# Host-side relayout of the expert gate/up weights, with the load, split and residual code that consumes them

A Trainium2 kernel in raw Bass, reviewed for correctness before it was run.

## The reference

~~~python
import numpy as np
import jax
import jax.numpy as jnp
def _softmax(x, axis=-1):
    return jax.nn.softmax(x, axis=axis)
def _gelu(x):
    return jax.nn.gelu(x, approximate=True)
def _silu(x):
    return jax.nn.silu(x)
def _sigmoid(x):
    return jax.nn.sigmoid(x)
def _layernorm(x, axis=-1, eps=1e-05):
    m = jnp.mean(x, axis=axis, keepdims=True)
    v = jnp.var(x, axis=axis, keepdims=True)
    return (x - m) / jnp.sqrt(v + eps)
def _scatter_add(tgt, idx, src, axis=0):
    return tgt.at[idx].add(src)
def _segment_sum(src, seg, n):
    return jax.ops.segment_sum(src, seg, n)
kernel_name = 'mk_decoder_preln_d1_seqx_r4_ada215'
def setup_inputs(seed: int=0):
    np.random.seed(seed)
    _w = jnp.asarray
    def _rec_inputs():
        import jax
        import jax.numpy as jnp
        _rk = jax.random.key(seed)
        x = -0.000125 + 0.9999 * jax.random.normal(jax.random.fold_in(_rk, 1), (4, 512, 512), jnp.float32)
        _lenS = 512 - jax.random.randint(jax.random.fold_in(_rk, 7), (4,), 0, max(1, 512 // 4) + 1, jnp.int32)
        _lenS2 = 64 - jax.random.randint(jax.random.fold_in(_rk, 8), (4,), 0, max(1, 64 // 4) + 1, jnp.int32)
        _ctx_2048P = jax.random.normal(jax.random.fold_in(_rk, 11), (4, 16, 512), jnp.float32)
        _ctx_2048c = jax.random.dirichlet(jax.random.fold_in(_rk, 511), 0.3 * jnp.ones((16,), jnp.float32), (4, 64))
        _ctx_2048t = jnp.einsum('bsk,bkd->bsd', _ctx_2048c, _ctx_2048P)
        _ctx_2048t = _ctx_2048t * jax.lax.rsqrt(jnp.mean(jnp.square(_ctx_2048t)) + 1e-12) * 0.953939
        ctx_2048 = -0.000514642 + 1.00011 * (_ctx_2048t + 0.3 * jax.random.normal(jax.random.fold_in(_rk, 611), (4, 64, 512), jnp.float32))
        _validS = jnp.arange(512)[None, :] < _lenS[:, None]
        _validS2 = jnp.arange(64)[None, :] < _lenS2[:, None]
        _causal = jnp.tril(jnp.ones((512, 512), dtype=bool))
        mask_BxS2_bk0 = jnp.logical_not(jnp.broadcast_to(_validS2[:, :], (4, 64)))
        return (x, ctx_2048, mask_BxS2_bk0)
    x, ctx_2048, mask_BxS2_bk0 = _rec_inputs()
    def _L0_attn_setup():
        import jax, jax.numpy as jnp
        import numpy as np
        HQ, HKV, HD = (32, 8, 64)
        G = HQ // HKV
        SCALE = HD ** (-0.5)
        def _rope(x, offset=0):
            B, L, H, hd = x.shape
            inv = 1.0 / 10000.0 ** (jnp.arange(0, hd, 2, dtype=jnp.float32) / hd)
            pos = jnp.arange(offset, offset + L, dtype=jnp.float32)
            f = pos[:, None] * inv[None, :]
            c = jnp.cos(f)[None, :, None, :]
            s = jnp.sin(f)[None, :, None, :]
            x1, x2 = (x[..., 0::2], x[..., 1::2])
            out = jnp.stack([x1 * c - x2 * s, x1 * s + x2 * c], axis=-1)
            return out.reshape(x.shape)
        key = jax.random.key(seed)
        ks = jax.random.split(key, 5)
        B, L, D = (2, 512, 512)
        w = 0.02
        return {'x': jax.random.normal(ks[0], (B, L, D), dtype=jnp.float32), 'Wq': jax.random.normal(ks[1], (HQ * HD, D), dtype=jnp.float32) * w, 'Wk': jax.random.normal(ks[2], (HKV * HD, D), dtype=jnp.float32) * w, 'Wv': jax.random.normal(ks[3], (HKV * HD, D), dtype=jnp.float32) * w, 'Wo': jax.random.normal(ks[4], (D, HQ * HD), dtype=jnp.float32) * w}
    _L0_attn_all = _L0_attn_setup()
    _L0_attn_in = {k: v for k, v in _L0_attn_all.items() if k in ('Wq', 'Wk', 'Wv', 'Wo')}
    del _L0_attn_all
    def _L0_xattn_setup():
        import jax, jax.numpy as jnp
        import numpy as np
        key = jax.random.key(seed)
        k1, k2, k3 = jax.random.split(key, 3)
        B, S, D, M = (8, 512, 512, 128)
        hidden_states = jax.random.normal(k1, (B, S, D), dtype=jnp.float32)
        memory_tokens = jax.random.normal(k2, (B, M, D), dtype=jnp.float32)
        memory_mask = jax.random.randint(k3, (B, M), 0, 2).astype(jnp.bool_)
        return {'hidden_states': hidden_states, 'memory_tokens': memory_tokens, 'memory_mask': memory_mask}
    _L0_xattn_all = _L0_xattn_setup()
    _L0_xattn_in = {k: v for k, v in _L0_xattn_all.items() if k in ()}
    del _L0_xattn_all
    def _L0_ffn_setup():
        import jax, jax.numpy as jnp
        import numpy as np
        ALPHA = 1.702
        LIMIT = 7.0
        TOP_K = 2
        E, H, I = (8, 512, 512)
        B, S = (2, 512)
        key = jax.random.key(seed)
        ks = jax.random.split(key, 7)
        return {'hidden_states': jax.random.normal(ks[0], (B, S, H), dtype=jnp.float32), 'router_weight': jax.random.normal(ks[1], (E, H), dtype=jnp.float32) * 0.02, 'router_bias': jax.random.normal(ks[2], (E,), dtype=jnp.float32) * 0.02, 'gate_up_proj': jax.random.normal(ks[3], (E, H, 2 * I), dtype=jnp.float32) * 0.02, 'gate_up_proj_bias': jax.random.normal(ks[4], (E, 2 * I), dtype=jnp.float32) * 0.02, 'down_proj': jax.random.normal(ks[5], (E, I, H), dtype=jnp.float32) * 0.02, 'down_proj_bias': jax.random.normal(ks[6], (E, H), dtype=jnp.float32) * 0.02}
    _L0_ffn_all = _L0_ffn_setup()
    _L0_ffn_in = {k: v for k, v in _L0_ffn_all.items() if k in ('router_weight', 'router_bias', 'gate_up_proj', 'gate_up_proj_bias', 'down_proj', 'down_proj_bias')}
    del _L0_ffn_all
    return {'x': x, 'ctx_2048': ctx_2048, 'mask_BxS2_bk0': mask_BxS2_bk0, 'L0_attn_Wq': _L0_attn_in['Wq'], 'L0_attn_Wk': _L0_attn_in['Wk'], 'L0_attn_Wv': _L0_attn_in['Wv'], 'L0_attn_Wo': _L0_attn_in['Wo'], 'L0_ffn_router_weight': _L0_ffn_in['router_weight'], 'L0_ffn_router_bias': _L0_ffn_in['router_bias'], 'L0_ffn_gate_up_proj': _L0_ffn_in['gate_up_proj'], 'L0_ffn_gate_up_proj_bias': _L0_ffn_in['gate_up_proj_bias'], 'L0_ffn_down_proj': _L0_ffn_in['down_proj'], 'L0_ffn_down_proj_bias': _L0_ffn_in['down_proj_bias']}
def reference(x, ctx_2048, mask_BxS2_bk0, L0_attn_Wq, L0_attn_Wk, L0_attn_Wv, L0_attn_Wo, L0_ffn_router_weight, L0_ffn_router_bias, L0_ffn_gate_up_proj, L0_ffn_gate_up_proj_bias, L0_ffn_down_proj, L0_ffn_down_proj_bias):
    import jax
    import jax.numpy as jnp
    def _L0_attn_ref(x, Wq, Wk, Wv, Wo):
        import jax, jax.numpy as jnp
        import numpy as np
        HQ, HKV, HD = (32, 8, 64)
        G = HQ // HKV
        SCALE = HD ** (-0.5)
        def _rope(x, offset=0):
            B, L, H, hd = x.shape
            inv = 1.0 / 10000.0 ** (jnp.arange(0, hd, 2, dtype=jnp.float32) / hd)
            pos = jnp.arange(offset, offset + L, dtype=jnp.float32)
            f = pos[:, None] * inv[None, :]
            c = jnp.cos(f)[None, :, None, :]
            s = jnp.sin(f)[None, :, None, :]
            x1, x2 = (x[..., 0::2], x[..., 1::2])
            out = jnp.stack([x1 * c - x2 * s, x1 * s + x2 * c], axis=-1)
            return out.reshape(x.shape)
        B, L, D = x.shape
        q = (x @ Wq.T).reshape(B, L, HQ, HD)
        k = (x @ Wk.T).reshape(B, L, HKV, HD)
        v = (x @ Wv.T).reshape(B, L, HKV, HD)
        q = _rope(q)
        k = _rope(k)
        qh = q.transpose(0, 2, 1, 3).reshape(B, HKV, G, L, HD)
        kh = k.transpose(0, 2, 1, 3)
        vh = v.transpose(0, 2, 1, 3)
        attn = jnp.einsum('bkgqd,bkld->bkgql', qh, kh) * SCALE
        causal = jnp.arange(L)[:, None] >= jnp.arange(L)[None, :]
        attn = jnp.where(causal[None, None, None], attn, -jnp.inf)
        p = jax.nn.softmax(attn, axis=-1)
        out = jnp.einsum('bkgql,bkld->bkgqd', p, vh)
        out = out.reshape(B, HQ, L, HD).transpose(0, 2, 1, 3).reshape(B, L, HQ * HD)
        return out @ Wo.T
    def _L0_xattn_ref(hidden_states, memory_tokens, memory_mask):
        import jax, jax.numpy as jnp
        import numpy as np
        B, S, D = hidden_states.shape
        scale = 1.0 / jnp.sqrt(jnp.asarray(D, hidden_states.dtype))
        scores = jnp.einsum('bsd,bmd->bsm', hidden_states, memory_tokens) * scale
        neg_inf = jnp.asarray(-1e+30, scores.dtype)
        scores = jnp.where(memory_mask[:, None, :], scores, neg_inf)
        attn = jax.nn.softmax(scores, axis=-1)
        readout = jnp.einsum('bsm,bmd->bsd', attn, memory_tokens)
        valid_b = jnp.any(memory_mask, axis=-1)
        out = jnp.where(valid_b[:, None, None], readout, jnp.zeros_like(readout))
        return out
    def _L0_ffn_ref(hidden_states, router_weight, router_bias, gate_up_proj, gate_up_proj_bias, down_proj, down_proj_bias):
        import jax, jax.numpy as jnp
        import numpy as np
        ALPHA = 1.702
        LIMIT = 7.0
        TOP_K = 2
        E, H, I = (8, 512, 512)
        B, S = (2, 512)
        bsz, seq_len, hidden = hidden_states.shape
        h = hidden_states.reshape(-1, hidden)
        T = h.shape[0]
        logits = h @ router_weight.T + router_bias
        top_vals, top_idx = jax.lax.top_k(logits, TOP_K)
        top_w = jax.nn.softmax(top_vals, axis=-1)
        scores = jnp.zeros_like(logits).at[jnp.arange(T)[:, None], top_idx].set(top_w)
        gate_up = jnp.einsum('th,ehj->etj', h, gate_up_proj) + gate_up_proj_bias[:, None, :]
        gate = gate_up[..., ::2]
        up = gate_up[..., 1::2]
        gate = jnp.minimum(gate, LIMIT)
        up = jnp.clip(up, -LIMIT, LIMIT)
        glu = gate * jax.nn.sigmoid(gate * ALPHA)
        act = (up + 1.0) * glu
        expert_out = jnp.einsum('eti,eih->eth', act, down_proj) + down_proj_bias[:, None, :]
        out = jnp.einsum('te,eth->th', scores, expert_out)
        return out.reshape(bsz, seq_len, hidden)
    x = x + _L0_attn_ref(_layernorm(x, axis=-1), L0_attn_Wq, L0_attn_Wk, L0_attn_Wv, L0_attn_Wo)
    x = x + _L0_xattn_ref(_layernorm(x, axis=-1), ctx_2048, mask_BxS2_bk0)
    x = x + _L0_ffn_ref(_layernorm(x, axis=-1), L0_ffn_router_weight, L0_ffn_router_bias, L0_ffn_gate_up_proj, L0_ffn_gate_up_proj_bias, L0_ffn_down_proj, L0_ffn_down_proj_bias)
    return x
_drawn_inputs = setup_inputs
def setup_inputs(seed=0):
    import zlib
    import numpy as np
    out = dict(_drawn_inputs(seed))
    spreads = {}
    factors = {'L0_attn_Wq': 5.91,
     'L0_attn_Wk': 5.687,
     'L0_ffn_router_bias': 4.413,
     'L0_ffn_gate_up_proj_bias': 8.0,
     'L0_ffn_down_proj_bias': 4.883}
    for name, (base, spread) in spreads.items():
        noise = np.random.default_rng([zlib.crc32(name.encode()), seed]).standard_normal(out[name].shape)
        drawn = base * np.exp(spread * noise) if base else spread * noise
        out[name] = jnp.asarray(drawn.astype(out[name].dtype))
    for name, factor in factors.items():
        out[name] = (out[name] * factor).astype(out[name].dtype)
    return out
~~~

## The kernel before

This version passed the check below.

Parts that the change does not touch are left out, as marked.

~~~python
from contextlib import ExitStack
import numpy as np
import concourse.bass as bass
from concourse import mybir
F32 = mybir.dt.float32
F32R = mybir.dt.float32r
U32 = mybir.dt.uint32
U8 = mybir.dt.uint8
ALU = mybir.AluOpType
ACT = mybir.ActivationFunctionType
AX = mybir.AxisListType
P = 128
B, L, D = 4, 512, 512
T = B * L
TT = T // P
DC = D // P
HQ, HKV, HD = 32, 8, 64
G = HQ // HKV
QB = L // P
MEM = 64
E, I = 8, 512
IB = I // P
EPS = 1e-5
NEG = -3.0e38
MASKED = -1e30
M_SCALE = float(np.float32(1.0) / np.sqrt(np.float32(D)))
ALPHA, LIMIT = 1.702, 7.0
GROUPS = HKV
HEADS = B * G
PASSES = ((0, 0), (0, 1), (1, 0))
P_AT = [0, P, 3 * P, 6 * P]
P_LEN = 10 * P
PT_ZERO = 4 * P
PT_AT = [0, 5 * P, 9 * P, 8 * P]
PT_LEN = 12 * P
UNITS = [[(0, 0), (0, 1), (0, 2), (0, 3)], [(1, 1), (1, 2), (1, 3), (3, 3)], [(2, 2), (2, 3)]]
UNIT_PT = [0, PT_AT[1], PT_AT[2]]
# ... lines 38 to 54 left out
def ln_norm(nc, pool, s, pre, t, src, dst, var_eps, half, rstd):
    k = t % 2
    pool.wait_ge(s[pre + "eps_done"], 2 * t + 2)
    nc.gpsimd.tensor_tensor(rstd[:, k:k + 1], var_eps[:, k, 0:1], half[:, :], ALU.pow).then_inc(s[pre + "rstd_done"], 1)
    pool.wait_ge(s[pre + "rstd_done"], t + 1)
    nc.gpsimd.tensor_scalar(dst, src, var_eps[:, k, 1:2], rstd[:, k:k + 1], ALU.add, ALU.mult).then_inc(s[pre + "norm_done"], 1)
def decoder_layer(nc, x, ctx, ctx_cols, mem_mask, wqkv, wo_rows, router_cols, router_b, gu_w, gu_b, down_w, down_b,
                  cos_t, sin_t, causal_t, ident_t, iota_t, out):
    stack = ExitStack()
    with stack:
        def sb(name, shape, dt=F32):
            return stack.enter_context(nc.sbuf_tensor(name, shape, dt))
        def sem(name):
            return stack.enter_context(nc.semaphore(name))
# ... lines 69 to 76 left out
        bank = [stack.enter_context(nc.psum_tensor(f"bank{i}", [P, 512], F32)) for i in range(8)]
# ... lines 78 to 80 left out
        def sa(name, shape, dt=F32):
            return attn.enter_context(nc.sbuf_tensor(name, shape, dt))
# ... lines 83 to 106 left out
        S_BANK, T_BANK, O_BANK, PJ_BANK, WO_BANK = bank[0:3], bank[3:5], bank[5], bank[6], bank[7]
# ... lines 108 to 117 left out
        def pe_ln(pe, t):
            pe.wait_ge(s["norm_done"], t + 1)
            wait(pe, s["ln_lo"], t - 3)
            for c in range(DC):
                last = nc.tensor.transpose(bank[t % 4][:, c * P:(c + 1) * P], ln_out[:, t % 2, c * P:(c + 1) * P], ident[:, :])
            last.then_inc(s["lnt_done"], 1)
        def pe_proj(pe, b, r):
            first = True
            for c in range(DC):
                for sp, mp in PASSES:
                    last = nc.tensor.matmul(PJ_BANK[:, :], w1[sp][:, c, r * P:(r + 1) * P], xn[mp][:, c, b * L:(b + 1) * L],
                                            start=first, stop=(c == DC - 1 and (sp, mp) == PASSES[-1]))
                    first = False
            last.then_inc(s["proj_done"], 1)
# ... lines 132 to 161 left out
            for j in range(QB):
                for a in range(2):
                    if j == 3:
                        rhs = pt[hb][a][:, PT_ZERO:PT_ZERO + 8 * P].rearrange("p (z c) -> p z c", z=2)[:, :, 0:P]
                        dst = O_BANK[:, 2 * P:4 * P].rearrange("p (z c) -> p z c", z=2)
                    else:
                        rhs = pt[hb][a][:, PT_AT[j]:PT_AT[j] + (QB - j) * P]
                        dst = O_BANK[:, j * P:4 * P]
                    last = nc.tensor.matmul(dst, v_st[:, vb, j, :], rhs, start=(j == 0 and a == 0), stop=(j == QB - 1 and a == 1))
            last.then_inc(s["pv_done"], 1)
        def pe_wo(pe, m, mb, t, dst=None):
            pe.wait_ge(s["o_lo_done"], 2 * m + 2)
            if dst is None:
                dst = WO_BANK
                wait(pe, s["wo_out_done"], 4 * m + t)
            first = True
            for k in range(2):
                for sp, mp in PASSES:
                    last = nc.tensor.matmul(dst[:, :], o_st[sp][:, 2 * mb + k, t * P:(t + 1) * P], w2[mp][:, k, :],
                                            start=first, stop=(k == 1 and (sp, mp) == PASSES[-1]))
                    first = False
            last.then_inc(s["wo_done"], 1)
        def pe_group(pe, g):
            for c in range(HEADS):
                b, h = divmod(c, G)
                n, m = HEADS * g + c, B * g + b
                begun = not (isinstance(g, int) and g == 0 and c == 0)
                more = not (isinstance(g, int) and g == GROUPS - 1 and c == HEADS - 1)
                next_batch = not (isinstance(g, int) and g == GROUPS - 1 and b == B - 1)
                last_batch = not (isinstance(g, int) and g == 0 and b == 0)
                next_group = not (isinstance(g, int) and g == GROUPS - 1)
                batch_before_last = not (isinstance(g, int) and g == 0 and b < 2)
                if begun:
                    pe_ptrans(pe, n - 1, (c + 1) % 2, 2)
                if more:
                    pe_scores(pe, n + 1, m if h < G - 1 else m + 1, (h + 1) % G, (b + (h == G - 1)) % 2)
                if h < 3 and b == 3 and next_batch:
                    pe.wait_ge(s["w1_lo_done"], 3 * g + 4 + h)
                if h == 0 and next_batch:
                    pe.wait_ge(s["v_lo_done"], m + 1)
                    pe_proj(pe, (b + 1) % B, 2)
                if h == 1 and next_batch:
                    pe.wait_ge(s["rope_in"], 3 * m + 4)
                    pe.wait_ge(s["vt_done"], m + 2)
                    pe_proj(pe, (b + 1) % B, 0)
                if h == 2 and next_batch:
                    pe.wait_ge(s["rope_in"], 3 * m + 5)
                    pe_proj(pe, (b + 1) % B, 1)
                if h == 3 and next_batch:
                    pe.wait_ge(s["rope_in"], 3 * m + 6)
                    pe_vt(pe, m + 1)
                if h == 3 and last_batch:
                    pe_wo(pe, m - 1, (b - 1) % 2, 2)
                pe_ptrans(pe, n, c % 2, 0)
                pe_ptrans(pe, n, c % 2, 1)
                if begun:
                    pe_pv(pe, n - 1, m if h else m - 1, (c + 1) % 2, (b if h else b + 1) % 2)
                if h in (1, 2) and last_batch:
                    if h == 1 and b == 1:
                        pe.wait_ge(s["w2_lo_done"], 2 * g + 2)
                    pe_wo(pe, m - 1, (b - 1) % 2, h - 1)
                if h == 0 and batch_before_last:
                    pe_wo(pe, m - 2, b % 2, 3)
        def act_split(dst, src, sem_):
            nc.scalar.activation(dst, src, ACT.Copy).then_inc(sem_, 1)
        def act_exp(act, n, hb):
# ... lines 228 to 232 left out
        def act_rope(act, m, r, mb):
            act.wait_ge(s["rope_sum"], 3 * m + r + 1)
            if r == 0:
                wait(act, s["scores_done"], 12 * m - 12)
                act_split(k_hi[0:HD, mb, :], rope[0:HD, mb, :], s["rope_hi"])
                act_split(k_hi[HD:P, mb, :], rope[0:HD, mb, :], s["rope_hi"])
            else:
                wait(act, s["scores_done"], 12 * m - 12 + 6 * r)
                act_split(q_st[0:HD, 2 * r - 2, :], rope[0:HD, (mb + r) % 2, :], s["rope_hi"])
                act_split(q_st[HD:P, 2 * r - 1, :], rope[HD:P, (mb + r) % 2, :], s["rope_hi"])
        def act_vt(act, m, r_sem_value):
            act.wait_ge(s["proj_done"], r_sem_value)
            wait(act, s["v_tr"], m)
            act_split(v_t[:, :], PJ_BANK[HD:P, :], s["vt_done"])
        def act_v(act, m, vb):
            act.wait_ge(s["v_tr"], m + 1)
            wait(act, s["pv_done"], 4 * m - 4)
            act_split(v_st[:, vb, :, 0:HD], PJ_BANK[:, 0:QB * HD].rearrange("p (j d) -> p j d", j=QB), s["v_hi_done"])
        def act_w1(act, g, r):
            act.wait_ge(s["w1_in"], 16 * g + 16)
            wait(act, s["proj_done"], 12 * g - (1, 0, 2)[r])
            act_split(w1[0][:, :, r * P:(r + 1) * P], w1_raw[:, :, r * P:(r + 1) * P], s["w1_hi_done"])
        def act_w2(act, g):
            act.wait_ge(s["w2_in"], 16 * g + 16)
            wait(act, s["wo_done"], 16 * g)
            for k in range(2):
                act_split(w2[0][:, k, :], w2_raw[:, k, :], s["w2_hi_done"])
        def act_pt(act, n, hb, u):
            act.wait_ge(s["ptrans_done"], 3 * n + u + 1)
            if u == 0:
                wait(act, s["pv_done"], n - 1)
            w = P * len(UNITS[u])
            act_split(pt[hb][0][:, UNIT_PT[u]:UNIT_PT[u] + w], T_BANK[u % 2][:, 0:w], s["pt_hi_done"])
        def act_opart(act, n):
            act.wait_ge(s["pv_done"], n + 1)
            wait(act, s["oadd_done"], n)
            act_split(o_part[:, :], O_BANK[HD:P, :], s["opart_done"])
        def act_o(act, n, m, k):
            act.wait_ge(s["oadd_done"], n + 1)
            wait(act, s["wo_done"], 4 * m - 4)
            act_split(o_st[0][:, k, :], o_f[:, :], s["o_hi_done"])
        def act_wo(act, m, t, src=WO_BANK):
            act.wait_ge(s["wo_done"], 4 * m + t + 1)
            wait(act, s["woacc_done"], 4 * m + t - 3)
            nc.scalar.activation(wo_out[:, t, :], src[:, :], ACT.Copy).then_inc(s["wo_out_done"], 1)
        def act_group(act, g):
            for c in range(HEADS):
                b, h = divmod(c, G)
                n, m = HEADS * g + c, B * g + b
                begun = not (isinstance(g, int) and g == 0 and c == 0)
                more = not (isinstance(g, int) and g == GROUPS - 1 and c == HEADS - 1)
                last_batch = not (isinstance(g, int) and g == 0 and b == 0)
                next_batch = not (isinstance(g, int) and g == GROUPS - 1 and b == B - 1)
                if begun:
# ... lines 287 to 313 left out
        def dve_lo(dst, src, hi, sem_):
            nc.vector.tensor_tensor(dst, src, hi.bitcast(F32), ALU.subtract).then_inc(sem_, 1)
        def dve_masked(dve, n, hb):
            wait(dve, s["ptrans_done"], 3 * n - 3)
# ... lines 318 to 340 left out
        def dve_q_lo(dve, m, r, mb):
            dve.wait_ge(s["rope_hi"], 6 * m + 2 * r + 2)
            a, c = 2 * r - 2, 2 * r - 1
            nc.vector.tensor_tensor(q_st[HD:P, a, :], rope[0:HD, (mb + r) % 2, :], q_st[0:HD, a, :].bitcast(F32), ALU.subtract)
            nc.vector.tensor_tensor(q_st[0:HD, c, :], rope[HD:P, (mb + r) % 2, :], q_st[HD:P, c, :].bitcast(F32), ALU.subtract).then_inc(s["q_lo_done"], 1)
        def dve_v(dve, m, vb):
            dve.wait_ge(s["v_hi_done"], m + 1)
            dve_lo(v_st[:, vb, :, HD:P], PJ_BANK[:, 0:QB * HD].rearrange("p (j d) -> p j d", j=QB), v_st[:, vb, :, 0:HD], s["v_lo_done"])
        def w1_lo(vec, eng, g, r):
            eng.wait_ge(s["w1_hi_done"], 3 * g + (2, 3, 1)[r])
            vec.tensor_tensor(w1[1][:, :, r * P:(r + 1) * P], w1_raw[:, :, r * P:(r + 1) * P],
                              w1[0][:, :, r * P:(r + 1) * P].bitcast(F32), ALU.subtract).then_inc(s["w1_lo_done"], 1)
        def dve_w2(dve, g):
            for k in range(2):
# ... lines 355 to 397 left out
        def pool_rope(pool, m, r, mb):
            pool.wait_ge(s["rope_in"], 3 * m + r + 1)
            rows = HD if r == 0 else P
            nc.gpsimd.tensor_tensor(rot[0:rows, :], rot[0:rows, :], sin[0:rows, :], ALU.mult).then_inc(s["rot_sin"], 1)
            pool.wait_ge(s["rot_sin"], 3 * m + r + 1)
            nc.gpsimd.tensor_tensor(rope[0:rows, (mb + r) % 2, :], rope[0:rows, (mb + r) % 2, :], rot[0:rows, :], ALU.add).then_inc(s["rope_sum"], 1)
        def pool_norm(pool, n, hb):
            pool.wait_ge(s["recip_done"], n + 1)
            settled(pool)
            for i in (3, 2, 1, 0):
                row = probs[:, hb, P_AT[i]:P_AT[i] + (i + 1) * P]
                nc.gpsimd.tensor_scalar(row, row, row_inv[:, hb, i:i + 1], 0.0, ALU.mult, ALU.add).then_inc(s["pnorm_done"], 1)
        def pool_k_lo(pool, m, mb):
            pool.wait_ge(s["rope_hi"], 6 * m + 2)
            wait(pool, s["pnorm_done"], 16 * m - 8)
            wait(pool, s["woacc_done"], 4 * m - 8)
            for half_ in range(2):
                nc.gpsimd.tensor_tensor(k_lo[half_ * HD:(half_ + 1) * HD, mb, :], rope[0:HD, mb, :], k_hi[0:HD, mb, :].bitcast(F32),
                                        ALU.subtract).then_inc(s["k_lo_done"], 1)
            pool.wait_ge(s["k_lo_done"], 2 * m + 2)
        def pool_woacc(pool, m, b, t):
            pool.wait_ge(s["wo_out_done"], 4 * m + t + 1)
            tile = x_res[:, b * QB + t, :]
            nc.gpsimd.tensor_tensor(tile, wo_out[:, t, :], tile, ALU.add).then_inc(s["woacc_done"], 1)
        def pool_group(pool, g):
            for c in range(HEADS):
# ... lines 424 to 439 left out
        def sp_w1(sp, g):
            wait(sp, s["w1_lo_done"], 3 * g)
            if not isinstance(g, int):
                settled(sp)
            sp.dma_start(w1_raw[:, :, :], wqkv[bass.ds(g * P, P), :, :]).then_inc(s["w1_in"], 16)
        def sp_w2(sp, g):
            wait(sp, s["w2_lo_done"], 2 * g)
            if not isinstance(g, int):
                settled(sp)
            sp.dma_start(w2_raw[:, :, :], wo_rows[bass.ds(g * P, P), :, :]).then_inc(s["w2_in"], 16)
        with nc.Block() as block:
            @block.sync
# ... lines 452 to 527 left out
            def _(dve):
# ... lines 529 to 563 left out
                dve_o(dve, HEADS * GROUPS // 2 - 1, 3)
            @block.gpsimd
            def _(pool):
                nc.gpsimd.memset(half[:, :], -0.5).then_inc(s["half_done"], 1)
                pool.wait_ge(s["half_done"], 1)
                for t in range(TT):
# ... lines 570 to 589 left out
        def st(name, shape, dt=F32):
            return stack.enter_context(nc.sbuf_tensor(name, shape, dt))
        ctx_raw = st("ctx_raw", [P, B, D])
        ctx_hi = st("ctx_hi", [P, B, D], F32R)
        ctx_lo = st("ctx_lo", [P, B, D], F32R)
        ctx_t = st("ctx_t", [P, B, DC, MEM])
        mask_u8 = st("mask_u8", [P, B * MEM], U8)
        mask_f = st("mask_f", [P, B, MEM])
        mask_add = st("mask_add", [P, B, MEM])
        valid = st("valid", [P, B])
        ln_t = st("ln_t", [P, 2, D])
        ln_h = st("ln_h", [P, 2, D])
        xt = st("xt", [P, DC, P])
        mv_h = st("mv_h", [P, 2, 2])
        var_eps_h = st("var_eps_h", [P, 2, 2])
        rstd_h = st("rstd_h", [P, 2])
        stats_h = st("stats_h", [P, 2, 6])
        m_sc = st("m_sc", [P, 2, MEM])
        m_neg = st("m_neg", [P, 2, 3])
        m_inv = st("m_inv", [P, 2, 2])
        a_st = st("a_st", [P, P], F32R)
        rw_raw = st("rw_raw", [P, DC, E])
        rw_t = st("rw_t", [P, DC, 2 * E], F32R)
        rb = st("rb", [P, E])
        iota = st("iota", [P, E])
        logits = st("logits", [P, 2, E])
        top = st("top", [P, 8])
        top_at = st("top_at", [P, 8], U32)
        top_f = st("top_f", [P, 2])
        gate2 = st("gate2", [P, 6])
        pick = st("pick", [P, 2, E])
        share = st("share", [P, TT, E])
        share_e = st("share_e", [P, TT, 1])
        share_parts = st("share_parts", [P, 2, P])
        share_t = st("share_t", [P, P], F32R)
        bias_rows = st("bias_rows", [P, D])
        down_bias = st("down_bias", [P, D], F32R)
        bias_out = st("bias_out", [P, 2, D])
        gu_raw = st("gu_raw", [P, 2, DC, 2 * P])
        dn_raw = st("dn_raw", [P, 2, D])
        bias_raw = st("bias_raw", [P, 2, 2])
        gu = [st("gu_hi", [P, 2, DC, 2, P], F32R), st("gu_lo", [P, 2, DC, 2, P], F32R)]
        dn = [st("dn_hi", [P, 2, D], F32R), st("dn_lo", [P, 2, D], F32R)]
        bias = st("bias", [P, 2, 2])
        gate = st("gate", [P, 2, L])
        up = st("up", [P, 2, L])
        sig = st("sig", [P, 2, L])
        act_st = [st("act_hi", [P, 2, L], F32R), st("act_lo", [P, 2, L], F32R)]
        names2 = []
        for pre in ("m_", "h_"):
            names2 += [pre + e for e in ("stat_done", "aggr_done", "eps_done", "rstd_done", "norm_done")]
        names2 += ["mem_in", "mask_in", "rw_in", "small_in", "bd_in", "ctx_hi_done", "ctx_lo_done", "ctx_t_in",
                   "mask_f_done", "mask_tab", "rw_hi_done", "rw_lo_done",
                   "mt_tr", "mt_done", "msc_done", "m1", "m3", "mexp_done", "msum_inv", "m_inv_done", "at_tr", "at_hi", "at_lo",
                   "read_done", "x_mem", "ht_tr", "ht_hi", "ht_lo", "log_done", "l1", "l2", "top_done", "topi_done", "diff_done",
                   "gexp_done", "g1", "g2", "g3", "topf_done", "p1", "share_done", "st_tr", "st_done", "bias_mm", "x_bias",
                   "share_e_done", "parts_zero", "parts_done", "bias_hi_done", "bias_lo_done", "bias_out_done",
                   "gu_in0", "gu_in1", "gu_hi_done", "gu_lo_done", "dn_hi_done", "dn_lo_done", "bias_done", "gu_mm", "gate_done", "up_done",
                   "sig_done", "glu_done", "act_done", "ah_done", "al_done", "dn_mm", "x_moe", "out_done"]
        z = {name: sem("z_" + name) for name in names2}
        STEPS = IB * B
        M_TR, M_SC, A_TR, A_OUT, H_TR, H_LOG, S_TR, S_OUT = bank
        def pe_m_trans(pe, t):
            pe.wait_ge(z["m_norm_done"], t + 1)
            wait(pe, z["mt_done"], t)
            for c in range(DC):
                last = nc.tensor.transpose(M_TR[:, c * P:(c + 1) * P], ln_t[:, t % 2, c * P:(c + 1) * P], ident[:, :])
            last.then_inc(z["mt_tr"], 1)
        def pe_m_scores(pe, t):
# ... lines 659 to 661 left out
            wait(pe, z["m1"], t)
            for c in range(DC):
                last = nc.tensor.matmul(M_SC[:, 0:MEM], xt[:, c, :], ctx_t[:, t // QB, c, :], start=(c == 0), stop=(c == DC - 1))
            last.then_inc(z["msc_done"], 1)
        def pe_a_trans(pe, t):
# ... lines 667 to 676 left out
        def pe_h_trans(pe, t):
            pe.wait_ge(z["h_norm_done"], t + 1)
            wait(pe, z["ht_lo"], t)
            for c in range(DC):
                last = nc.tensor.transpose(H_TR[:, c * P:(c + 1) * P], ln_h[:, t % 2, c * P:(c + 1) * P], ident[:, :])
            last.then_inc(z["ht_tr"], 1)
        def pe_logits(pe, t):
# ... lines 684 to 687 left out
            for a in range(2):
                for c in range(DC):
                    last = nc.tensor.matmul(H_LOG[:, 0:2 * E], xn[a][:, c, t * P:(t + 1) * P], rw_t[:, c, :],
                                            start=(a == 0 and c == 0), stop=(a == 1 and c == DC - 1))
            last.then_inc(z["log_done"], 1)
        def pe_s_trans(pe, t):
# ... lines 694 to 702 left out
        def act_ctx(act, b):
            act.wait_ge(z["mem_in"], 32)
            act_split(ctx_hi[:, b, :], ctx_raw[:, b, :], z["ctx_hi_done"])
        def pool_ctx(pool, b):
            pool.wait_ge(z["ctx_hi_done"], b + 1)
            nc.gpsimd.tensor_tensor(ctx_lo[:, b, :], ctx_raw[:, b, :], ctx_hi[:, b, :].bitcast(F32), ALU.subtract).then_inc(z["ctx_lo_done"], 1)
        def act_mt(act, t):
            act.wait_ge(z["mt_tr"], t + 1)
            wait(act, z["msc_done"], t)
            nc.scalar.activation(xt[:, :, :], M_TR[:, :].rearrange("p (c n) -> p c n", c=DC), ACT.Copy).then_inc(z["mt_done"], 1)
        def act_m_exp(act, t):
            act.wait_ge(z["m3"], t + 1)
            k = t % 2
            nc.scalar.activation(m_sc[:, k, :], m_sc[:, k, :], ACT.Exp, bias=m_neg[:, k, 1:2], accum_out=m_neg[:, k, 2:3]).then_inc(z["mexp_done"], 1)
        def act_at(act, t):
            act.wait_ge(z["at_tr"], t + 1)
            wait(act, z["read_done"], t)
            act_split(a_st[0:MEM, :], A_TR[0:MEM, 0:P], z["at_hi"])
        def act_ht(act, t):
            act.wait_ge(z["ht_tr"], t + 1)
# ... lines 723 to 734 left out
        def dve_scores_and_top(dve, tm, th):
# ... lines 736 to 754 left out
            if h:
                dve.wait_ge(z["top_done"], th + 1)
                nc.vector.tensor_tensor(gate2[:, 0:1], top[:, 1:2], top[:, 0:1], ALU.subtract).then_inc(z["diff_done"], 1)
                nc.vector.max_index(top_at[:, :], top[:, :], logits[:, 1, :]).then_inc(z["topi_done"], 1)
        def dve_sum_and_shares(dve, tm, th):
# ... lines 760 to 785 left out
        def dve_at(dve, t):
            dve.wait_ge(z["at_hi"], t + 1)
            nc.vector.tensor_tensor(a_st[MEM:P, :], A_TR[0:MEM, 0:P], a_st[0:MEM, :].bitcast(F32), ALU.subtract).then_inc(z["at_lo"], 1)
        def dve_ht(dve, t):
            dve.wait_ge(z["ht_hi"], t + 1)
            dve_lo(xn[1][:, :, t * P:(t + 1) * P], H_TR[:, :].rearrange("p (c n) -> p c n", c=DC), xn[0][:, :, t * P:(t + 1) * P], z["ht_lo"])
        def dve_x_mem(dve, t):
            dve.wait_ge(z["read_done"], t + 1)
            dve.wait_ge(z["m_inv_done"], t + 1)
            nc.vector.scalar_tensor_tensor(out=x_res[:, t, :], in0=A_OUT[:, :], scalar=m_inv[:, t % 2, 1:2], in1=x_res[:, t, :],
                                           op0=ALU.mult, op1=ALU.add).then_inc(z["x_mem"], 1)
        def pool_parts(pool, t):
            k = t % 2
            if t == 0:
                pool.wait_ge(z["parts_zero"], 2)
            pool.wait_ge(z["share_done"], t + 1)
            wait(pool, z["st_tr"], t - 1)
            for at in (0, 2 * 32):
                nc.gpsimd.tensor_scalar(share_parts[:, k, at:at + E].bitcast(F32R), share[:, t, :], 1.0, 0.0, ALU.mult, ALU.add).then_inc(z["parts_done"], 1)
            pool.wait_ge(z["parts_done"], 3 * t + 2)
            nc.gpsimd.tensor_tensor(share_parts[:, k, 32:32 + E], share[:, t, :], share_parts[:, k, 0:E], ALU.subtract).then_inc(z["parts_done"], 1)
        def pool_bias(pool, t):
            pool.wait_ge(z["bias_out_done"], t + 1)
            nc.gpsimd.tensor_tensor(x_res[:, t, :], bias_out[:, t % 2, :], x_res[:, t, :], ALU.add).then_inc(z["x_bias"], 1)
        M_AT, EXP_AT, READ_AT, ADD_AT, H_AT, TOP_AT, S_AT, B_AT = range(1, 9)
        ROUNDS = TT + B_AT
        def on(step, k, t_of):
            if 0 <= k - t_of < TT:
                step(k - t_of)
        def sp_weights(sp, e, ib):
            k, u = ib % 2, IB * e + ib
            wait(sp, z["gu_lo_done"], u - 1)
            wait(sp, z["gu_hi_done"], u - 1)
            wait(sp, z["dn_lo_done"], u - 1)
            wait(sp, z["bias_done"], 2 * u - 2)
            if not isinstance(e, int):
                settled(sp)
            gu_rows = gu_w.rearrange("e h j -> (e h) j")[bass.ds(e * D, D), 2 * P * ib:2 * P * (ib + 1)]
            sp.dma_start(gu_raw[:, k, :, :], gu_rows.rearrange("(c p) j -> p c j", p=P)).then_inc(z[f"gu_in{k}"], 16)
            sp.dma_start(dn_raw[:, k, :], down_w.rearrange("e i h -> (e i) h")[bass.ds(e * I + ib * P, P), :]).then_inc(z[f"gu_in{k}"], 16)
            sp.dma_start(bias_raw[:, k, :], gu_b.rearrange("e (q s) -> (e q) s", s=2)[bass.ds(e * I + ib * P, P), :]).then_inc(z[f"gu_in{k}"], 16)
        def raw_in(ib, e):
            return 96 * e + 48 * (ib // 2) + 48
        def act_weights(act, e, ib):
            k, u = ib % 2, IB * e + ib
            act.wait_ge(z[f"gu_in{k}"], raw_in(ib, e))
            wait(act, z["dn_mm"], 4 * B * (u - 1))
            act_split(gu[0][:, k, :, :, :].rearrange("p c s i -> p c i s"), gu_raw[:, k, :, :].rearrange("p c (i s) -> p c i s", s=2), z["gu_hi_done"])
            act_split(dn[0][:, k, :], dn_raw[:, k, :], z["dn_hi_done"])
        def pool_weights(pool, e, ib):
            k, u = ib % 2, IB * e + ib
            pool.wait_ge(z[f"gu_in{k}"], raw_in(ib, e))
            pool.wait_ge(z["gu_hi_done"], u + 1)
            nc.gpsimd.tensor_tensor(gu[1][:, k, :, :, :].rearrange("p c s i -> p c i s"), gu_raw[:, k, :, :].rearrange("p c (i s) -> p c i s", s=2),
                                    gu[0][:, k, :, :, :].rearrange("p c s i -> p c i s").bitcast(F32), ALU.subtract).then_inc(z["gu_lo_done"], 1)
            pool.wait_ge(z["dn_hi_done"], u + 1)
            nc.gpsimd.tensor_tensor(dn[1][:, k, :], dn_raw[:, k, :], dn[0][:, k, :].bitcast(F32), ALU.subtract).then_inc(z["dn_lo_done"], 1)
        def dve_bias(dve, e, ib):
            k, u = ib % 2, IB * e + ib
            dve.wait_ge(z[f"gu_in{k}"], raw_in(ib, e))
            wait(dve, z["up_done"], B * (u - 1))
            nc.vector.tensor_scalar(bias[:, k, 0:1], bias_raw[:, k, 0:1], 0.0, None, ALU.add).then_inc(z["bias_done"], 1)
            nc.vector.tensor_scalar(bias[:, k, 1:2], bias_raw[:, k, 1:2], 1.0, None, ALU.add).then_inc(z["bias_done"], 1)
        def pe_gu(pe, e, st_, sides=(0, 1)):
            ib, b = divmod(st_, B)
            k, i = ib % 2, STEPS * e + st_
            pe.wait_ge(z["gu_lo_done"], IB * e + ib + 1)
            wait(pe, z["up_done"], i - 1)
            for side in sides:
                first = True
                for c in range(DC):
                    for sp_, mp in PASSES:
                        last = nc.tensor.matmul(bank[2 * (st_ % 2) + side][:, :], gu[sp_][:, k, c, side, :], xn[mp][:, c, b * L:(b + 1) * L],
                                                start=first, stop=(c == DC - 1 and (sp_, mp) == PASSES[-1]))
                        first = False
                last.then_inc(z["gu_mm"], 1)
        def pe_dn(pe, e, st_):
            ib = st_ // B
            k, i = ib % 2, STEPS * e + st_
            pe.wait_ge(z["al_done"], i + 1)
            pe.wait_ge(z["dn_lo_done"], IB * e + ib + 1)
            for t in range(QB):
                wait(pe, z["x_moe"], QB * i - QB + t + 1)
                for sp_, mp in PASSES:
                    last = nc.tensor.matmul(bank[4 + t][:, :], act_st[sp_][:, st_ % 2, t * P:(t + 1) * P], dn[mp][:, k, :],
                                            start=((sp_, mp) == PASSES[0]), stop=((sp_, mp) == PASSES[-1]))
                last.then_inc(z["dn_mm"], 1)
        def dve_gu(dve, e, st_):
            ib = st_ // B
            k, i, w = ib % 2, STEPS * e + st_, st_ % 2
            dve.wait_ge(z["bias_done"], 2 * (IB * e + ib) + 2)
            dve.wait_ge(z["gu_mm"], 2 * i + 1)
            nc.vector.tensor_scalar(gate[:, w, :], bank[2 * w][:, :], bias[:, k, 0:1], LIMIT, ALU.add, ALU.min).then_inc(z["gate_done"], 1)
# ... lines 879 to 905 left out
        def act_hi(act, e, st_):
            i, w = STEPS * e + st_, st_ % 2
            act.wait_ge(z["act_done"], i + 1)
            wait(act, z["dn_mm"], QB * (i - 1))
            act_split(act_st[0][:, w, :], up[:, w, :], z["ah_done"])
        def act_step(act, e, st_):
            act_sigmoid(act, e, st_)
            act_hi(act, e, st_)
        def next_unit(e, ib):
            return (e, ib + 1) if ib + 1 < IB else (e + 1, 0)
        def pe_expert(pe, e, final):
            for st_ in range(STEPS):
                if st_ + 1 < STEPS and (st_ or not isinstance(e, int) or e):
                    pe_gu(pe, e, st_ + 1)
                elif st_ + 1 == STEPS and not final:
                    pe_gu(pe, e + 1, 0)
                pe_dn(pe, e, st_)
        def act_expert(act, e, final):
            for st_ in range(STEPS):
                if st_ + 1 < STEPS:
                    act_step(act, e, st_ + 1)
                elif not final:
                    act_step(act, e + 1, 0)
                if st_ % B == 1 and not (final and st_ // B == IB - 1):
                    act_weights(act, *next_unit(e, st_ // B))
        def dve_expert(dve, e, final):
# ... lines 932 to 955 left out
        with nc.Block() as block:
# ... lines 957 to 1007 left out
            def _(act):
                for k in range(ROUNDS + 1):
                    on(lambda t: act_bias_out(act, t), k, B_AT)
                    on(lambda t: act_mt(act, t), k, M_AT)
                    if k == M_AT:
                        act_ctx(act, 0)
                        act.wait_ge(z["rw_in"], 16)
                        act_split(rw_t[:, :, 0:E], rw_raw[:, :, :], z["rw_hi_done"])
                    on(lambda t: act_at(act, t), k, READ_AT)
                    on(lambda t: act_ht(act, t), k, H_AT)
# ... lines 1018 to 1022 left out
                    if k == H_AT:
                        act.wait_ge(z["bd_in"], 48)
                        act_split(down_bias[:, :], bias_rows[:, :], z["bias_hi_done"])
                    if k == TT:
                        act_weights(act, 0, 0)
# ... lines 1028 to 1036 left out
            def _(dve):
                def tile_in(k, t_of):
                    return k - t_of if 0 <= k - t_of < TT else None
                for k in range(ROUNDS):
# ... lines 1041 to 1062 left out
                    if k == TOP_AT:
                        dve.wait_ge(z["bias_hi_done"], 1)
                        nc.vector.tensor_tensor(down_bias[2 * 32:P, :], bias_rows[2 * 32:P, :], down_bias[2 * 32:P, :].bitcast(F32), ALU.subtract).then_inc(z["bias_lo_done"], 1)
                    if k == ROUNDS - 3:
                        dve_bias(dve, 0, 0)
# ... lines 1068 to 1073 left out
                dve.wait_ge(z["x_bias"], TT)
                dve_expert(dve, 0, False)
                with dve.Fori(1, E - 1) as e:
                    dve_expert(dve, e, False)
                dve_expert(dve, E - 1, True)
            @block.gpsimd
            def _(pool):
                nc.gpsimd.memset(bias_rows[:, :], 0.0).then_inc(z["parts_zero"], 1)
                nc.gpsimd.memset(share_parts[:, :, :], 0.0).then_inc(z["parts_zero"], 1)
                for k in range(ROUNDS + 1):
                    if k < TT:
                        wait(pool, z["mt_tr"], k - 1)
                        ln_norm(nc, pool, z, "m_", k, x_res[:, k, :], ln_t[:, k % 2, :], var_eps, half, rstd)
                    t = k - ADD_AT
                    if 0 <= t < TT:
                        wait(pool, z["ht_tr"], t - 1)
                        ln_norm(nc, pool, z, "h_", t, x_res[:, t, :], ln_h[:, t % 2, :], var_eps_h, half, rstd_h)
                    if M_AT <= k < M_AT + B:
                        pool_ctx(pool, k - M_AT)
                    on(lambda t: pool_parts(pool, t), k, TOP_AT)
                    on(lambda t: pool_bias(pool, t), k, B_AT)
                    if k == TT:
                        pool_weights(pool, 0, 0)
                pool_expert(pool, 0, False)
                with pool.Fori(1, E - 1) as e:
                    pool_expert(pool, e, False)
                pool_expert(pool, E - 1, True)
def _laid_out(inputs):
    x, ctx = inputs["x"], inputs["ctx_2048"]
    wq, wk, wv, wo = (inputs[f"L0_attn_W{n}"] for n in "qkvo")
    router = inputs["L0_ffn_router_weight"]
    by_group = np.concatenate([w.reshape(GROUPS, -1, D) for w in (wq, wk, wv)], axis=1)
    return {
        "x": x,
        "ctx": ctx,
        "ctx_cols": ctx.reshape(B, MEM, DC, P).transpose(3, 0, 2, 1),
        "mask": inputs["mask_BxS2_bk0"],
        "wqkv": by_group.reshape(GROUPS, 3 * P, DC, P).transpose(0, 3, 2, 1).reshape(GROUPS * P, DC, 3 * P),
        "wo_rows": wo.reshape(D, GROUPS, 2, P).transpose(1, 3, 2, 0).reshape(GROUPS * P, 2, D),
        "router_cols": router.reshape(E, DC, P).transpose(2, 1, 0),
        "router_bias": inputs["L0_ffn_router_bias"],
        "gate_up": inputs["L0_ffn_gate_up_proj"],
        "gate_up_bias": inputs["L0_ffn_gate_up_proj_bias"],
        "down": inputs["L0_ffn_down_proj"],
        "down_bias": inputs["L0_ffn_down_proj_bias"],
    }
def _constants():
    inv = (1.0 / 10000.0 ** (np.arange(0, HD, 2, dtype=np.float32) / HD)).astype(np.float32)
    angle = (np.arange(L, dtype=np.float32)[:, None] * inv[None, :]).astype(np.float32)
    row = (np.arange(P) % HD) // 2
    sign = np.where(np.arange(P) % 2 == 0, -1.0, 1.0)[:, None]
    cos = np.cos(angle.astype(np.float64)).T[row].astype(np.float32)
    sin = (np.sin(angle.astype(np.float64)).T[row] * sign).astype(np.float32)
    causal = np.where(np.arange(L)[None, :] - (L - P) <= np.arange(P)[:, None], 0.0, NEG).astype(np.float32)
    iota = np.broadcast_to(np.arange(E, dtype=np.float32), (P, E)).copy()
    return {"cos": cos, "sin": sin, "causal": causal, "ident": np.eye(P, dtype=np.float32), "iota": iota}
def kernel(**inputs):
    import concourse.bacc as bacc
    from concourse.bass_utils import run_bass_kernel_spmd
    nc = bacc.Bacc("TRN2", target_bir_lowering=False, num_devices=1, dynamic_dma_scratch_size=1024)
    arrays, args = {}, []
    for name, a in _laid_out({name: np.asarray(a) for name, a in inputs.items()}).items():
        arrays[f"in_{name}"] = np.ascontiguousarray(a)
    for name, a in _constants().items():
        arrays[f"const_{name}"] = a
    for name, a in arrays.items():
        args.append(nc.dram_tensor(name, a.shape, mybir.dt.from_np(a.dtype), kind="ExternalInput").ap())
    out = nc.dram_tensor("out", (B, L, D), F32, kind="ExternalOutput").ap()
    decoder_layer(nc, *args, out)
    r = run_bass_kernel_spmd(nc, [arrays], core_ids=[0])
    return r.results[0]["out"]
~~~

## The change

The gate/up projection weights are permuted on the host, so that each (expert, 128-column block) unit is one contiguous block of 128 rows with gate and up columns already separated. The load of a unit becomes one DMA with a single 4 KiB run per partition. The ScalarE copy into the high part and the GpSimd subtraction into the low part then walk all operands in storage order instead of de-interleaving pairs on the chip. An unused local in the attention PE loop is removed as well.

~~~diff
--- before.py
+++ after.py
@@ -188,9 +188,8 @@
                 begun = not (isinstance(g, int) and g == 0 and c == 0)
                 more = not (isinstance(g, int) and g == GROUPS - 1 and c == HEADS - 1)
                 next_batch = not (isinstance(g, int) and g == GROUPS - 1 and b == B - 1)
                 last_batch = not (isinstance(g, int) and g == 0 and b == 0)
-                next_group = not (isinstance(g, int) and g == GROUPS - 1)
                 batch_before_last = not (isinstance(g, int) and g == 0 and b < 2)
                 if begun:
                     pe_ptrans(pe, n - 1, (c + 1) % 2, 2)
                 if more:
@@ -624,9 +623,9 @@
         share_t = st("share_t", [P, P], F32R)
         bias_rows = st("bias_rows", [P, D])
         down_bias = st("down_bias", [P, D], F32R)
         bias_out = st("bias_out", [P, 2, D])
-        gu_raw = st("gu_raw", [P, 2, DC, 2 * P])
+        gu_raw = st("gu_raw", [P, 2, DC, 2, P])
         dn_raw = st("dn_raw", [P, 2, D])
         bias_raw = st("bias_raw", [P, 2, 2])
         gu = [st("gu_hi", [P, 2, DC, 2, P], F32R), st("gu_lo", [P, 2, DC, 2, P], F32R)]
         dn = [st("dn_hi", [P, 2, D], F32R), st("dn_lo", [P, 2, D], F32R)]
@@ -819,26 +818,24 @@
             wait(sp, z["dn_lo_done"], u - 1)
             wait(sp, z["bias_done"], 2 * u - 2)
             if not isinstance(e, int):
                 settled(sp)
-            gu_rows = gu_w.rearrange("e h j -> (e h) j")[bass.ds(e * D, D), 2 * P * ib:2 * P * (ib + 1)]
-            sp.dma_start(gu_raw[:, k, :, :], gu_rows.rearrange("(c p) j -> p c j", p=P)).then_inc(z[f"gu_in{k}"], 16)
+            sp.dma_start(gu_raw[:, k, :, :, :], gu_w[bass.ds((e * IB + ib) * P, P), :, :, :]).then_inc(z[f"gu_in{k}"], 16)
             sp.dma_start(dn_raw[:, k, :], down_w.rearrange("e i h -> (e i) h")[bass.ds(e * I + ib * P, P), :]).then_inc(z[f"gu_in{k}"], 16)
             sp.dma_start(bias_raw[:, k, :], gu_b.rearrange("e (q s) -> (e q) s", s=2)[bass.ds(e * I + ib * P, P), :]).then_inc(z[f"gu_in{k}"], 16)
         def raw_in(ib, e):
             return 96 * e + 48 * (ib // 2) + 48
         def act_weights(act, e, ib):
             k, u = ib % 2, IB * e + ib
             act.wait_ge(z[f"gu_in{k}"], raw_in(ib, e))
             wait(act, z["dn_mm"], 4 * B * (u - 1))
-            act_split(gu[0][:, k, :, :, :].rearrange("p c s i -> p c i s"), gu_raw[:, k, :, :].rearrange("p c (i s) -> p c i s", s=2), z["gu_hi_done"])
+            act_split(gu[0][:, k, :, :, :], gu_raw[:, k, :, :, :], z["gu_hi_done"])
             act_split(dn[0][:, k, :], dn_raw[:, k, :], z["dn_hi_done"])
         def pool_weights(pool, e, ib):
             k, u = ib % 2, IB * e + ib
             pool.wait_ge(z[f"gu_in{k}"], raw_in(ib, e))
             pool.wait_ge(z["gu_hi_done"], u + 1)
-            nc.gpsimd.tensor_tensor(gu[1][:, k, :, :, :].rearrange("p c s i -> p c i s"), gu_raw[:, k, :, :].rearrange("p c (i s) -> p c i s", s=2),
-                                    gu[0][:, k, :, :, :].rearrange("p c s i -> p c i s").bitcast(F32), ALU.subtract).then_inc(z["gu_lo_done"], 1)
+            nc.gpsimd.tensor_tensor(gu[1][:, k, :, :, :], gu_raw[:, k, :, :, :], gu[0][:, k, :, :, :].bitcast(F32), ALU.subtract).then_inc(z["gu_lo_done"], 1)
             pool.wait_ge(z["dn_hi_done"], u + 1)
             nc.gpsimd.tensor_tensor(dn[1][:, k, :], dn_raw[:, k, :], dn[0][:, k, :].bitcast(F32), ALU.subtract).then_inc(z["dn_lo_done"], 1)
         def dve_bias(dve, e, ib):
             k, u = ib % 2, IB * e + ib
@@ -1100,9 +1097,9 @@
                 pool_expert(pool, E - 1, True)
 def _laid_out(inputs):
     x, ctx = inputs["x"], inputs["ctx_2048"]
     wq, wk, wv, wo = (inputs[f"L0_attn_W{n}"] for n in "qkvo")
-    router = inputs["L0_ffn_router_weight"]
+    router, gate_up = inputs["L0_ffn_router_weight"], inputs["L0_ffn_gate_up_proj"]
     by_group = np.concatenate([w.reshape(GROUPS, -1, D) for w in (wq, wk, wv)], axis=1)
     return {
         "x": x,
         "ctx": ctx,
@@ -1111,9 +1108,9 @@
         "wqkv": by_group.reshape(GROUPS, 3 * P, DC, P).transpose(0, 3, 2, 1).reshape(GROUPS * P, DC, 3 * P),
         "wo_rows": wo.reshape(D, GROUPS, 2, P).transpose(1, 3, 2, 0).reshape(GROUPS * P, 2, D),
         "router_cols": router.reshape(E, DC, P).transpose(2, 1, 0),
         "router_bias": inputs["L0_ffn_router_bias"],
-        "gate_up": inputs["L0_ffn_gate_up_proj"],
+        "gate_up": gate_up.reshape(E, DC, P, IB, P, 2).transpose(0, 3, 2, 1, 5, 4).reshape(E * IB * P, DC, 2, P),
         "gate_up_bias": inputs["L0_ffn_gate_up_proj_bias"],
         "down": inputs["L0_ffn_down_proj"],
         "down_bias": inputs["L0_ffn_down_proj_bias"],
     }
~~~

## The check

The check is the build for the chip, then a run in the instruction-level simulator with its race detector on. The run must end, and the outputs must be finite and agree with the reference within bounds. The ways it can end:

A. it passes
B. a data race: two accesses to the same memory (SBUF, PSUM or DRAM) that nothing orders, a PSUM bank conflict among them
C. a semaphore race: a wait that different increments can meet, or an increment or clear that is not ordered with a wait and can change what the wait sees
D. deadlock or hang: instructions wait on each other for ever, whether the build finds the cycle, the simulator stops, or the run times out
E. NaN or inf turns up in an output or on the way
F. wrong values: finite, but they differ from the reference by more than the check allows
G. a read of memory that was never written or still holds another tile's data, or an access out of bounds
H. the build refuses the kernel: no space, an operand or instruction that the hardware rules do not allow, or a check of the builder such as low-precision accumulation
I. the chip stops the program with an error

## The review, before the run

**Layout (largest risk).** Before, `gu_raw[p,k,c,j]` held `gate_up[e, 128c+p, 256ib+j]`, and the split sent `j = 2i+s` to `gu[p,k,c,s,i]`.

Now `gate_up.reshape(E, DC, P, IB, P, 2)` names the axes (e, c, p, ib, i, s). The sizes fit: 512 = 4·128 and 1024 = 4·128·2. `transpose(0, 3, 2, 1, 5, 4)` gives (e, ib, p, c, s, i), and the reshape folds e, ib, p into row `(e*4+ib)*128+p`.

The DMA reads rows `bass.ds((e * IB + ib) * P, P)`, so `gu_raw[p,k,c,s,i] = gate_up[e, 128c+p, 256ib+2i+s]`. A straight copy gives the same `gu` as before. Side 0 is the even (gate) columns and side 1 the odd (up) columns, matching `gate_up[..., ::2]` and `[..., 1::2]`. `pe_gu` still reads `gu[sp_][:, k, c, side, :]`.

**Pairing with the other weights.** Output column i of block ib is still channel `ib*128+i`. The bias rows and down rows start at `e * I + ib * P`, which equals the new `(e*IB+ib)*P` as I = 512, so all three DMAs name the same unit.

**Bounds.** The last unit starts at (7·4+3)·128 = 3968 and ends at 4096, the first dimension of the new DRAM tensor. Every row is filled by the host array, and `np.ascontiguousarray` materialises the transpose. The dictionary key keeps its place, so the positional argument `gu_w` still receives it.

**Dynamic index.** Inside `Fori`, `e` is a symbolic value. Sums with a constant, and products of such sums, are already used, as in `4 * B * (u - 1)` with `u = IB * e + ib`; `e * I + ib * P` already feeds a `ds`. The new expression is of the same affine kind. This builder path is the place that deserves the least trust.

**DMA shape.** Both sides are [128, 4, 2, 128]. The SBUF side takes partitions from its first dimension, and the rest is one 1024-element run inside the `k` half. The DMA page of the Trainium skill ("DMA: Bandwidth & Descriptors") puts the limit at 65,535 descriptors per engine; 128 rows with at most eight short runs each are far below it.

**Semaphores.** Each `sp_weights` still issues three DMAs of 16, 48 on `gu_in{k}`. Two units per parity per expert give 96. `raw_in` for e=7, ib=3 is 672+48+48 = 768 = 16·48. The counts are unchanged, and consumers wait for the full sum.

**Reuse of `gu_raw`.** Unit u overwrites half `u%2`, last used by unit u−2. `wait(sp, z["gu_lo_done"], u - 1)` and the `gu_hi_done` wait cover units 0 to u−2. The new reads stay in the same half, and each reader still emits one increment.

**Reuse of `gu_hi` and `gu_lo`.** `act_weights` waits on `dn_mm` ≥ 16(u−1), so PE has finished unit u−2. `pool_weights` waits for `gu_hi_done` ≥ u+1, which carries that order to the low part. `pe_gu` waits on `gu_lo_done`.

**Operand rules.** Old operands had three free dimensions with a transposed inner pair. The new ones have three contiguous free dimensions, so they need no more pattern space. The output dtypes stay F32R, and `.bitcast(F32)` still views equal-size elements. PSUM is not touched.

**Space.** `gu_raw` remains 2·4·256·4 = 8 KiB per partition.

**Numerics.** The same values are rounded and subtracted, and the matmuls run in the same order; only addresses within the raw buffer change. Every `gu` element is written before use.

**Removed local.** The full body of `pe_group` is shown and never uses `next_group`.

The remaining doubt is an elided line that indexes `gu_raw` or `gu_w` in the old form. All visible users were converted together.

A 95%, B 1%, C 0.5%, D 0.5%, E 0.3%, F 1%, G 0.5%, H 1%, I 0.2%.

Forecast: A.

## The result

The version passed the check.

## Which parts matter

Each of these was run through the same check:

- the change without its part at lines 192 to 192 (from `next_group = not (isinstance(g, int) and g == GROUPS - 1)`) of the kernel before: passed the check
- the change without its part at lines 823 to 824 (from `gu_rows = gu_w.rearrange("e h j -> (e h) j")[bass.ds(e * D, D), 2 * P `) of the kernel before: was refused by the build ("ValueError: Input dims and shape must have the same length. input_dims = [["e"], ["h"], ["j"]], input_shape = [4096, 4, 2, 128] /   line 1140, in kernel: decoder_layer(nc, *args, out) /   line 955, in decoder_layer: @block.sync")
- the change without its part at lines 839 to 840 (from `nc.gpsimd.tensor_tensor(gu[1][:, k, :, :, :].rearrange("p c s i -> p c`) of the kernel before: was refused by the build ("ValueError: Input dims and shape must have the same length. input_dims = [["p"], ["c"], ["i", "s"]], input_shape = [128, 4, 2, 128] /   line 1140, in kernel: decoder_layer(nc, *args, out) /   line 1077, in decoder_layer: @block.gpsimd")

## Why

The change moves one permutation from the chip to the host. It holds because the array, the DMA, the split and the subtraction now name the same axes in the same order.

**The permutation.** `gate_up.reshape(E, DC, P, IB, P, 2)` has axes (e, c, p, ib, i, s), and `.transpose(0, 3, 2, 1, 5, 4)` gives (e, ib, p, c, s, i). After the fold to `E * IB * P` rows, row `(e * IB + ib) * P + p` holds, at [c, s, i], the weight `gate_up[e, 128c+p, 256ib+2i+s]`. The old code reached the same element through `gu_raw[p, k, c, 2i+s]` and the on-chip rearrange `"p c (i s) -> p c i s"`. The contents of `gu` are therefore unchanged, and `pe_gu`, which reads `gu[sp_][:, k, c, side, :]`, needed no edit.

One slip that would hurt here is ending the transpose in `4, 5` instead of `5, 4`. The element count would still fit the final reshape, so no shape would object, and gate and up columns would stay interleaved inside a block read as separated. That variant was not run.

**The row start.** `bass.ds((e * IB + ib) * P, P)` must name the same unit as the bias and down loads, which start at `e * I + ib * P`. With I = IB·P = 512 the two are equal. The last start is (7·4+3)·128 = 3968, and 3968+128 is the full 4096 rows.

**The counts.** `sp_weights` still issues three DMAs of 16 per unit, 48 in all. Each expert sends two units to each parity, hence 96 in `raw_in`. For e = 7, ib = 3 the wait is 672+48+48 = 768, which is 16 units of 48. Splitting the new load into two DMAs without touching `raw_in` would have let consumers go on before all data had landed. That variant was not run.

**Reuse of the raw half.** Unit u overwrites the half of unit u−2. `wait(sp, z["gu_lo_done"], u - 1)` and the matching `gu_hi_done` wait mean that the ScalarE copy and the GpSimd subtraction of units 0 to u−2 have completed. Each reader still carries one increment, so these waits mean what they meant before.

**Reuse of `gu`.** `act_weights` waits for `dn_mm` at 4·4·(u−1), which is 16 per unit over units 0 to u−2. The GpSimd write follows `gu_hi_done` at u+1, and PE waits on `gu_lo_done`.

**What the partial runs show.** With the old DMA lines kept, the build stopped with `input_dims = [["e"], ["h"], ["j"]], input_shape = [4096, 4, 2, 128]`. With the old GpSimd lines kept, it stopped with `input_dims = [["p"], ["c"], ["i", "s"]], input_shape = [128, 4, 2, 128]`. Both edits are therefore required by the new ranks. Leaving `next_group` in place passed, so its removal has no bearing on the result.

**Not settled.** No run keeps the old ScalarE split, the old host array or the old `gu_raw` shape alone. The bodies of `settled` and `wait` are among the lines left out, so their part in the ordering is taken from the unchanged, passing kernel before. No timing is shown, so any gain in speed is open.

## On a chip

The pass shows values and ordering in the simulator, not speed: whether one 4 KiB run per partition beats the four 1 KiB runs of the old load was not measured. The run lengths follow from the code. The Trainium skill's page on DMA, "DMA: Bandwidth & Descriptors", limits a DMA issued from SP to 65,535 descriptors per engine, and this load is far below that.

## The review in hindsight

The forecast was right. The deciding step was writing the six host axes out and landing on `gu_raw[p,k,c,s,i] = gate_up[e, 128c+p, 256ib+2i+s]`, the same element the old rearrange delivered. The pairing check with the bias and down rows and the count of 768 closed the other two likely faults.

The review named the dynamic `ds` expression as the place deserving the least trust. It built and ran, as the same affine form already in the code suggested.

One refinement follows from the partial runs. The closing doubt, a leftover use in the old form, was not tied to a letter. In the two places tested, such a leftover is refused by the build because the ranks differ, so those two belong under H; an elided use was not tested. One silent risk lay in the order of the transpose, which the review did work out.

## What to carry to other kernels

When a permutation moves from the chip to the host, write each axis by name from the host array through the DMA to the last reader, and compare the element index with the old path. Do not rely on shape checks for this: in the runs above they caught uses whose rank no longer fitted, and nothing there shows them catching two axes swapped with the same element count. Check also that the number of DMAs per unit still matches the semaphore targets, and that every sibling load starts at the same unit.
